# A change to a kernel

A Trainium2 kernel in Tile for eight cores. Each change is traced through the code before it is run; then its result is given, and at the end why.

## The inputs

From the reference program:

~~~python
kernel_name = 'mk_adaln_d1_jaxref_r8_442876'
~~~

The reference program's inputs, by name, type and shape, before any split over the cores:

~~~text
L0_attn_X: bfloat16 [4, 1024, 128]
L0_attn_Wq: bfloat16 [128, 128]
L0_attn_bq: bfloat16 [128]
L0_attn_Wk: bfloat16 [128, 128]
L0_attn_bk: bfloat16 [128]
L0_attn_Wv: bfloat16 [128, 128]
L0_attn_bv: bfloat16 [128]
L0_attn_Wo: bfloat16 [128, 128]
L0_attn_bo: bfloat16 [128]
L0_ffn_Wqkv: bfloat16 [6, 128, 3072]
L0_ffn_q_scale: bfloat16 [6, 64]
L0_ffn_k_scale: bfloat16 [6, 64]
L0_ffn_Wo: bfloat16 [6, 1024, 128]
L0_ffn_ln_g: bfloat16 [6, 128]
L0_ffn_ln_b: bfloat16 [6, 128]
L0_ffn_W1: bfloat16 [6, 128, 682]
L0_ffn_b1: bfloat16 [6, 682]
L0_ffn_W2: bfloat16 [6, 341, 128]
L0_ffn_b2: bfloat16 [6, 128]
L0_c: bfloat16 [4, 128]
L0_wmod: bfloat16 [128, 768]
~~~

## The kernel

This version passes the check below.

~~~python
import numpy as np
import ml_dtypes
import concourse.bass as bass
from concourse import mybir
AF = mybir.ActivationFunctionType
ALU = mybir.AluOpType
bf = mybir.dt.bfloat16
f32 = mybir.dt.float32
T = 512
H = 34
W = H + T
NEG = -1e30
GROUPS = [list(range(8))]
LN_SET = "natural_log_exp_and_others"
def input_shard_spec():
    return {}
def _tables():
    half = np.arange(0, 64, 2, dtype=np.float64)
    inv = 1.0 / 10000.0 ** (half / 64)
    base = (half + 0.4 * 64) / (1.4 * 64)
    t = np.arange(-H, T, dtype=np.float64)
    ang = inv[:, None] * t[None, :]
    sc = base[:, None] ** ((t[None, :] - 239.0) / 16.0)
    tabs = np.stack([np.cos(ang) * sc, np.sin(ang) * sc, np.cos(ang) / sc, np.sin(ang) / sc])
    tabs = np.tile(tabs, (1, 4, 1)).transpose(1, 0, 2)
    kk = (np.arange(128) % 64)[:, None]
    a = np.arange(96)[None, :]
    m = np.where((kk <= a) & (a <= kk + 32), 0.0, NEG)
    mask = np.tile(m, (1, 4))
    a = np.arange(33)[None, :]
    m = np.where((kk < 33) & (kk - 32 <= a) & (a <= kk), 0.0, NEG)
    mask_h = np.tile(m, (1, 2))
    grp = np.arange(128) // 32
    sel = np.zeros((128, 4, 16))
    for w in range(2):
        for s in range(2):
            for g in range(4):
                sel[grp == g, w * 2 + s, w * 8 + s * 4 + g] = 1.0
    p = np.arange(128)
    dsel = (p[:, None] == 32 * (p[None, :] // 32) + 8) * 1.0
    cst = np.concatenate(
        [np.eye(128), mask, mask_h, sel.reshape(128, 64), np.full((128, 128), 1.0 / 128), np.eye(128) - 1.0 / 128, dsel], axis=1
    )
    selb = np.zeros((16, 4, 128))
    for w in range(2):
        for s in range(2):
            for g in range(4):
                selb[w * 8 + s * 4 + g, w * 2 + s, grp == g] = 1.0
    b = ml_dtypes.bfloat16
    return (
        np.ascontiguousarray(tabs.astype(b)),
        np.ascontiguousarray(cst.astype(b)),
        np.ascontiguousarray(selb.reshape(16, 512).astype(b)),
    )
def kernel(tc, ins, outs):
    nc = tc.nc
    V, A, G, PE = nc.vector, nc.scalar, nc.gpsimd, nc.tensor
    pid = nc.partition_id()
    odd = pid % 2
    tabs_np, cst_np, selb_np = _tables()
    tabs_d = nc.inline_tensor(tabs_np, name="k_tabs")
    cst_d = nc.inline_tensor(cst_np, name="k_cst")
    selb_d = nc.inline_tensor(selb_np, name="k_selb")
    flag_np = np.zeros((8, 128), np.float32)
    flag_np[1::2] = 1.0
    flag_d = nc.inline_tensor(flag_np, name="k_flag")
    X = ins["L0_attn_X"].rearrange("b s d -> (b s) d")
    with (
        tc.sbuf_pool(name="wts", bufs=1) as wp,
        tc.sbuf_pool(name="keep", bufs=1) as kp,
        tc.psum_pool(name="big", bufs=3) as big,
        tc.psum_pool(name="small", bufs=2) as small,
        tc.manual_schedule(engines={mybir.EngineType.PE, mybir.EngineType.Activation}),
    ):
        def bigt(name):
            return big.tile([128, 2, 512], f32, name=name, tag="big")
        def smallt(name, shape=(128, 512), dt=f32):
            return small.tile(list(shape), dt, name=name, tag="small")
        A.preload_act_table_set(LN_SET)
        sp, gq = nc.sync, nc.gpsimd
        early = tc.sbuf_pool(name="early", bufs=1)
        prep = early.__enter__()
        Xt = prep.tile([128, 8, 128], bf, name="Xt")
        cst = kp.tile([128, 128 + 384 + 66 + 64 + 384], bf, name="cst")
        wat = prep.tile([128, 4, 128], bf, name="wat")
        wmod = prep.tile([128, 768], bf, name="wmod")
        bv_row = prep.tile([1, 128], bf, name="bv_row")
        R = prep.tile([128, 128], bf, name="R")
        R2 = prep.tile([128, 128], bf, name="R2")
        V.memset(R[:], 0.0)
        V.memset(R2[:], 0.0)
        nc.scalar.dma_start(out=cst[:], in_=cst_d[:, :])
        sp.dma_start(out=Xt[:, 0:4, :], in_=X[bass.ds(pid * 512, 512), :].rearrange("(p t) d -> p t d", t=4))
        nc.scalar.dma_start(
            out=Xt[:, 4:8, :],
            in_=X[bass.ds((pid // 2) * 1024 + (1 - odd) * 512, 512), :].rearrange("(p t) d -> p t d", t=4),
        )
        for i, nm in enumerate(("Wq", "Wk", "Wv", "Wo")):
            sp.dma_start(out=wat[:, i, :], in_=ins["L0_attn_" + nm][:, :])
        ident = cst[:, 0:128]
        mask = cst[:, 128:512]
        mask_h = cst[:, 512:578]
        sel = cst[:, 578:642].rearrange("p (k m) -> p k m", k=4)
        mean_w = cst[:, 642:770]
        center = cst[:, 770:898]
        dsel = cst[:, 898:1026]
        rows, o, n0 = {}, 0, None
        def put(name, n):
            nonlocal o
            rows[name] = o
            o += n
            if n0 is None:
                return R[o - n : o, :]
            return R2[o - n - n0 : o - n0, :]
        b1 = ins["L0_ffn_b1"]
        c_row = put("c", 1)
        gq.dma_start(out=c_row, in_=ins["L0_c"][bass.ds(pid // 2, 1), :])
        for nm in ("bq", "bk"):
            src = ins["L0_attn_" + nm].rearrange("(u g e) -> u g e", u=4, g=4)
            gq.dma_start(out=put(nm, 4).rearrange("u (g e) -> u g e", g=4)[:, :, 0:8], in_=src)
        gq.dma_start(out=put("bo", 1), in_=ins["L0_attn_bo"].rearrange("(o d) -> o d", o=1))
        gq.dma_start(out=bv_row[:], in_=ins["L0_attn_bv"].rearrange("(o d) -> o d", o=1))
        sp.dma_start(out=wmod[:], in_=ins["L0_wmod"][:, :])
        n0 = o
        tabs = kp.tile([128, 4, W], bf, name="tabs")
        sp.dma_start(out=tabs[:], in_=tabs_d[:, :, :])
        selb = kp.tile([16, 4, 128], bf, name="selb")
        sp.dma_start(out=selb[:], in_=selb_d[:, :].rearrange("k (w m) -> k w m", w=4))
        flag = kp.tile([128, 1], f32, name="flag")
        gq.dma_start(out=flag[:], in_=flag_d[bass.ds(pid, 1), :].rearrange("o p -> p o"))
        wv_all = wp.tile([128, 6, 1024], bf, name="wv_all")
        wo_all = wp.tile([128, 6, 8, 128], bf, name="wo_all")
        w1_all = wp.tile([128, 6, 682], bf, name="w1_all")
        w2_all = wp.tile([128, 6, 3, 128], bf, name="w2_all")
        wqk = []
        def load_wqk(l):
            t_ = wp.tile([128, 2048], bf, name="wstage", bufs=1)
            sp.dma_start(out=t_[:], in_=ins["L0_ffn_Wqkv"][l, :, 0:2048])
            t2_ = wp.tile([128, 2, 4, 2, 4, 32], bf, name="wqk", bufs=3)
            for w in range(2):
                G.tensor_copy(
                    t2_[:, w].rearrange("d u a g e -> d u g a e"),
                    t_[:, 1024 * w : 1024 * w + 1024].rearrange("d (u g a e) -> d u g a e", u=4, g=4, a=2),
                )
            wqk.append(t2_)
        sp.dma_start(out=w1_all[:], in_=ins["L0_ffn_W1"].rearrange("l d f -> d l f"))
        load_wqk(0)
        sp.dma_start(out=wv_all[:], in_=ins["L0_ffn_Wqkv"][:, :, 2048:3072].rearrange("l d f -> d l f"))
        sp.dma_start(out=wo_all[:], in_=ins["L0_ffn_Wo"].rearrange("l (c p) d -> p l c d", p=128))
        for l in range(6):
            sp.dma_start(out=w2_all[:, l, 0:2, :], in_=ins["L0_ffn_W2"][l, 0:256, :].rearrange("(c p) d -> p c d", p=128))
        sp.dma_start(out=w2_all[0:85, :, 2, :], in_=ins["L0_ffn_W2"][:, 256:341, :].rearrange("l p d -> p l d"))
        sp.dma_start(out=put("lng", 6), in_=ins["L0_ffn_ln_g"][:, :])
        sp.dma_start(out=put("lnb", 6), in_=ins["L0_ffn_ln_b"][:, :])
        sp.dma_start(out=put("b2", 6), in_=ins["L0_ffn_b2"][:, :])
        for nm, src in (("qs", "L0_ffn_q_scale"), ("ks", "L0_ffn_k_scale")):
            for ab in range(2):
                dst = put(f"{nm}{ab}", 6)
                for g in range(4):
                    sp.dma_start(out=dst[:, 32 * g : 32 * g + 32], in_=ins[src][:, 32 * ab : 32 * ab + 32])
        for c in range(3):
            for nm, off in (("b1a", 0), ("b1g", 341)):
                n = min(128, 341 - c * 128)
                sp.dma_start(out=put(f"{nm}{c}", 6)[:, 0:n], in_=b1[:, off + c * 128 : off + c * 128 + n])
        for l in range(1, 6):
            load_wqk(l)
        nrows = o
        vec = kp.tile([128, nrows], f32, name="vec")
        ps = smallt("ps_vec0", (128, 128), bf)
        PE.transpose(ps[:], R[:], ident)
        V.tensor_copy(vec[:, 0:n0], ps[:, 0:n0])
        def load_vec():
            ps = smallt("ps_vec1", (128, 128), bf)
            PE.transpose(ps[:], R2[:], ident)
            V.tensor_copy(vec[:, n0:nrows], ps[:, 0 : nrows - n0])
        def vcol(name, i=0, n=1):
            return vec[:, rows[name] + i : rows[name] + i + n]
        eps = kp.tile([128, 1], f32, name="eps")
        V.memset(eps[:], 1e-5)
        ones1 = kp.tile([1, 128], bf, name="ones1")
        V.memset(ones1[:], 1.0)
        nqs = kp.tile([128, 12], f32, name="nqs")
        with tc.sbuf_pool(name="mod", bufs=1) as mp:
            e_ = mp.tile([128, 1], f32, name="e_")
            A.activation(e_[:], vcol("c"), AF.Exp, scale=-1.0)
            V.tensor_scalar(e_[:], e_[:], 1.0, None, op0=ALU.add)
            V.reciprocal(e_[:], e_[:])
            sf = mp.tile([128, 1], f32, name="sf")
            V.tensor_tensor(sf[:], vcol("c"), e_[:], op=ALU.mult)
            sc_ = mp.tile([128, 3], bf, name="sc_")
            for j in range(3):
                V.tensor_copy(sc_[:, j : j + 1], sf[:])
                if j < 2:
                    V.tensor_tensor(sf[:], sf[:], sc_[:, j : j + 1], op=ALU.subtract)
            mod = kp.tile([128, 6], f32, name="mod")
            ps = smallt("ps_mod", (128, 6, 3))
            for j in range(6):
                PE.matmul(ps[:, j, :], wmod[:, 128 * j : 128 * j + 128], sc_[:], start=True, stop=True)
            V.tensor_reduce(mod[:], ps[:], op=ALU.add, axis=mybir.AxisListType.X)
            V.tensor_scalar(mod[:, 1:2], mod[:, 1:2], 1.0, None, op0=ALU.add)
            V.tensor_scalar(mod[:, 4:5], mod[:, 4:5], 1.0, None, op0=ALU.add)
            for j in (2, 5):
                sg = mp.tile([128, 1], f32, name=f"sg{j}")
                ab_ = mp.tile([128, 1], f32, name=f"ab{j}")
                V.tensor_scalar(sg[:], mod[:, j : j + 1], 0.0, 2.0, op0=ALU.is_ge, op1=ALU.mult)
                V.tensor_scalar(sg[:], sg[:], -1.0, None, op0=ALU.add)
                V.tensor_scalar(ab_[:], mod[:, j : j + 1], -1.0, None, op0=ALU.mult)
                V.tensor_tensor(ab_[:], ab_[:], mod[:, j : j + 1], op=ALU.max)
                V.tensor_scalar(ab_[:], ab_[:], 0.25, None, op0=ALU.max)
                V.tensor_tensor(mod[:, j : j + 1], sg[:], ab_[:], op=ALU.mult)
            gabo = kp.tile([128, 1], f32, name="gabo")
            V.tensor_tensor(gabo[:], mod[:, 2:3], vcol("bo"), op=ALU.mult)
        sa, ca1, ga, sb_, cb1, gb = (mod[:, j : j + 1] for j in range(6))
        X1 = kp.tile([128, T], f32, name="X1res")
        rall = kp.tile([128, 6 * 64], f32, name="rall")
        rng_a = kp.tile([128, 4, 2], f32, name="rng_a")
        with tc.sbuf_pool(name="att", bufs=1) as ap, tc.sbuf_pool(name="attp", bufs=4) as app:
            st = ap.tile([128, 8, 6], f32, name="st")
            mv = ap.tile([128, 8, 2], f32, name="mv")
            for k in range(8):
                V.bn_stats(st[:, k, :], Xt[:, k, :])
            for k in range(8):
                V.bn_aggr(mv[:, k, :], st[:, k, :])
            rs = ap.tile([128, 8], f32, name="rs")
            A.activation(rs[:], mv[:, :, 1], AF.Ln, bias=eps[:])
            A.activation(rs[:], rs[:], AF.Exp, scale=-0.5)
            xn = ap.tile([128, 8, 128], bf, name="xn")
            for k in range(8):
                V.tensor_scalar(xn[:, k, :], Xt[:, k, :], mv[:, k, 0:1], rs[:, k : k + 1], op0=ALU.subtract, op1=ALU.mult)
            hT = ap.tile([128, 1024], bf, name="hT")
            for m in range(2):
                ps = smallt("ps_hT", (128, 4, 128), bf)
                for k in range(4):
                    PE.transpose(ps[:, k, :], xn[:, 4 * m + k, :], ident)
                V.tensor_scalar(
                    hT[:, 512 * m : 512 * m + 512].rearrange("d (p t) -> d t p", t=4), ps[:], ca1, sa, op0=ALU.mult, op1=ALU.add
                )
            xTb = ap.tile([128, T], f32, name="xTb")
            ps = smallt("ps_xT", (128, 4, 128), bf)
            for k in range(4):
                PE.transpose(ps[:, k, :], Xt[:, k, :], ident)
            V.tensor_scalar(xTb[:].rearrange("d (p t) -> d t p", t=4), ps[:], gabo[:], None, op0=ALU.add)
            wpad = ap.tile([128, 2, 4, 4, 32], bf, name="wpad")
            G.memset(wpad[:], 0.0)
            wopad = ap.tile([128, 4, 4, 32], bf, name="wopad")
            G.memset(wopad[:], 0.0)
            G.tensor_copy(wopad[:, :, :, 0:8], wat[:, 3, :].rearrange("d (u g e) -> d u g e", u=4, g=4))
            wvT = ap.tile([128, 128], bf, name="wvT")
            woT = ap.tile([128, 4, 128], bf, name="woT")
            ps = smallt("ps_w", (128, 3, 128), bf)
            for i in range(3):
                PE.transpose(ps[:, i, :], wat[:, i, :], ident)
            for i in (1, 0):
                V.tensor_copy(wpad[:, i, :, :, 0:8], ps[:, i, :].rearrange("d (u g e) -> d u g e", u=4, g=4))
            V.tensor_copy(wvT[:], ps[:, 2, :])
            QT = ap.tile([128, 4, 512], bf, name="QT")
            KT = ap.tile([128, 4, 1024], bf, name="KT")
            VA = ap.tile([128, 8, 16, 32], bf, name="VA")
            G.memset(VA[:], 0.0)
            G.memset(VA[:, :, :, 8:9], 1.0)
            oT = ap.tile([128, 4, 512], bf, name="oT")
            acc = {}
            pm = {}
            def proj_k(u, m):
                ps = smallt("ps_k")
                PE.matmul(ps[:], wpad[:, 1, u].rearrange("d g e -> d (g e)"), hT[:, 512 * m : 512 * m + 512], start=True, stop=True)
                V.tensor_scalar(KT[:, u, 512 * m : 512 * m + 512], ps[:], vcol("bk", u), None, op0=ALU.add)
            def proj_q(u):
                ps = smallt("ps_q")
                PE.matmul(ps[:], wpad[:, 0, u].rearrange("d g e -> d (g e)"), hT[:, 0:512], start=True, stop=True)
                V.tensor_scalar(QT[:, u, :], ps[:], vcol("bq", u), None, op0=ALU.add)
            def proj_v(m):
                ps = smallt("ps_v", (128, 4, 128))
                for k in range(4):
                    kb = 4 * m + k
                    PE.matmul(ps[:, k, :], hT[:, 128 * kb : 128 * kb + 128], wvT[:], start=True, stop=False)
                    PE.matmul(ps[:, k, :], ones1[:], bv_row[:], start=False, stop=True)
                V.tensor_copy(VA[:, 4 * m : 4 * m + 4, :, 0:8], ps[:].rearrange("p k (h e) -> p k h e", h=16))
            def scores(u, kb):
                sc = [bigt("sca"), bigt("scb")]
                for g in range(4):
                    r0 = slice(32 * g, 32 * g + 8)
                    PE.matmul(sc[g // 2][:, g % 2, :], KT[r0, u, 128 * kb : 128 * kb + 128], QT[r0, u, :], start=True, stop=True, tile_position=(32 * g, 0))
                for i in range(2):
                    p_ = app.tile([128, 2, 512], bf, name="pm", bufs=6)
                    A.activation(p_[:], sc[i][:], AF.Exp, scale=1.0 / float(np.sqrt(8.0)))
                    pm[u, kb, i] = p_
            def values(u, kb):
                if kb == 0:
                    acc[u] = smallt("acc")
                for g in range(4):
                    PE.matmul(
                        acc[u][32 * g : 32 * g + 32, :], VA[:, kb, 4 * u + g, :], pm[u, kb, g // 2][:, g % 2, :],
                        start=(kb == 0), stop=(kb == 7), tile_position=(0, 32 * g), skip_group_check=True,
                    )
            accS, accH = {}, {}
            def finish_a(u):
                a_ = accS[u] = app.tile([128, 512], f32, name="accS", bufs=2)
                V.tensor_copy(a_[:], acc[u][:])
                h_ = accH[u] = app.tile([128, 2, 512], bf, name="accH", bufs=2)
                V.tensor_copy(h_[:, 0, :], a_[:])
                V.tensor_tensor(h_[:, 1, :], a_[:], h_[:, 0, :], op=ALU.subtract)
            def finish_b(u):
                ps = smallt("ps_den")
                for i in range(2):
                    PE.matmul(ps[:], dsel, accH[u][:, i, :], start=(i == 0), stop=(i == 1))
                rec = app.tile([128, 512], f32, name="rec", bufs=2)
                V.reciprocal(rec[:], ps[:])
                V.tensor_tensor(oT[:, u, :], accS[u][:], rec[:], op=ALU.mult)
                V.tensor_reduce(rng_a[:, u, 0:1], rec[:], op=ALU.max, axis=mybir.AxisListType.X)
                V.tensor_reduce(rng_a[:, u, 1:2], rec[:], op=ALU.min, axis=mybir.AxisListType.X)
            if True:
                proj_k(0, 0)
                proj_q(0)
                steps = [(u, kb) for u in range(4) for kb in range(8)]
                scores(*steps[0])
                proj_k(0, 1)
                for k, (u, kb) in enumerate(steps):
                    if k + 1 < 32:
                        scores(*steps[k + 1])
                    if k == 0:
                        proj_v(0)
                    values(u, kb)
                    if k == 2:
                        proj_v(1)
                    if u < 3 and kb in (3, 4, 5):
                        (lambda: proj_k(u + 1, 0), lambda: proj_k(u + 1, 1), lambda: proj_q(u + 1))[kb - 3]()
                    if kb == 7:
                        finish_a(u)
                    if u > 0 and kb == 0:
                        finish_b(u - 1)
                    if k == 12:
                        ps = smallt("ps_wo4", (128, 4, 128), bf)
                        for i in range(4):
                            PE.transpose(ps[:, i, :], wopad[:, i].rearrange("d g e -> d (g e)"), ident)
                        V.tensor_copy(woT[:], ps[:])
                    if k == 19:
                        load_vec()
                        V.tensor_scalar(nqs[:, 0:6], vcol("qs1", 0, 6), -1.0, None, op0=ALU.mult)
                        V.tensor_scalar(nqs[:, 6:12], vcol("ks1", 0, 6), -1.0, None, op0=ALU.mult)
                    if k == 20:
                        lnb_b = kp.tile([128, 6], bf, name="lnb_b")
                        V.tensor_copy(lnb_b[:], vcol("lnb", 0, 6))
                    if k == 26:
                        ps = smallt("ps_b1", (128, 6, 6))
                        for c in range(3):
                            n = min(128, 341 - 128 * c)
                            for ag in range(2):
                                f0 = 341 * ag + 128 * c
                                for l in range(6):
                                    PE.matmul(ps[0:n, 2 * c + ag, l : l + 1], w1_all[:, l, f0 : f0 + n], lnb_b[:, l : l + 1], start=True, stop=True)
                        for c in range(3):
                            n = min(128, 341 - 128 * c)
                            dst = vcol(f"b1a{c}", 0, 12)[0:n]
                            V.tensor_tensor(dst, dst, ps[0:n, 2 * c : 2 * c + 2, :].rearrange("p a l -> p (a l)"), op=ALU.add)
                        for l in range(6):
                            G.tensor_scalar(w1_all[:, l, :], w1_all[:, l, :], vcol("lng", l), 1.0, op0=ALU.mult, op1=ALU.mult)
                finish_b(3)
                ps = smallt("ps_x1")
                for u in range(4):
                    PE.matmul(ps[:], woT[:, u, :], oT[:, u, :], start=(u == 0), stop=(u == 3))
                V.scalar_tensor_tensor(X1[:], ps[:], ga, xTb[:], op0=ALU.mult, op1=ALU.add)
        early.__exit__(None, None, None)
        with (
            tc.sbuf_pool(name="st2", bufs=2) as s2,
            tc.sbuf_pool(name="wk", bufs=3) as wk,
            tc.sbuf_pool(name="wk1", bufs=1) as w1p,
        ):
            def ln_rstd(ps_, n):
                sq_ = wk.tile([128, n], bf, name="lnsq", tag="lnsq", bufs=1)
                A.activation(sq_[:], ps_, AF.Square)
                pv_ = smallt("ps_var", (128, n))
                PE.matmul(pv_[:], mean_w, sq_[:], start=True, stop=True)
                lv = wk.tile([128, n], f32, name="lnv", tag="lnv", bufs=1)
                A.activation(lv[:], pv_[:], AF.Ln, bias=eps[:])
                A.activation(lv[:], lv[:], AF.Exp, scale=-0.5)
                return lv
            every = [kp.tile([128, 8, H], bf, name=f"every{i}") for i in range(2)]
            def exchange(tail, l):
                ev = every[l % 2]
                with tc.collective(replica_groups=GROUPS, shared_outs=[ev[:]], sems=1) as cc:
                    cc.remote_dma_broadcast_einops(ev[:], tail[:], remote_sem=cc.sems[0], repeat="R p f -> S p R f")
                    cc.wait_inc(cc.sems[0], 16, acquire=[ev[:]])
                return ev
            x = s2.tile([128, T], f32, name="x")
            x1b = wk.tile([128, T], bf, name="x1b", bufs=1)
            V.tensor_copy(x1b[:], X1[:])
            ps = smallt("ps_mean")
            PE.matmul(ps[:], mean_w, x1b[:], start=True, stop=True)
            xc = wk.tile([128, T], f32, name="xc", bufs=1)
            V.tensor_tensor(xc[:], X1[:], ps[:], op=ALU.subtract)
            rstd = ln_rstd(xc[:], T)
            V.tensor_tensor(xc[:], xc[:], rstd[:], op=ALU.mult)
            V.tensor_scalar(x[:], xc[:], cb1, sb_, op0=ALU.mult, op1=ALU.add)
            tail = s2.tile([128, H], bf, name="tail")
            V.tensor_copy(tail[:], x[:, T - H : T])
            ev = exchange(tail, 0)
            xs = s2.tile([128, W], bf, name="xs")
            A.copy(xs[0:64, H : H + T], x[0:64, :])
            V.tensor_copy(xs[64:128, H + 1 : H + T], x[64:128, 0 : T - 1])
            vtile, vhalo = [], []
            for i in range(2):
                if i == 0:
                    vt = kp.tile([128, 8, 8, 66], bf, name=f"V{i}")
                    G.memset(vt[:, :, :, 64:66], 1.0)
                vh = kp.tile([128, 8, 66], bf, name=f"VH{i}")
                G.memset(vh[:, :, 64:66], 1.0)
                G.tensor_scalar(vh[:, :, 64:66], vh[:, :, 64:66], flag[:], None, op0=ALU.mult)
                vtile.append(vt)
                vhalo.append(vh)
            flag64 = kp.tile([128, 64], bf, name="flag64")
            G.memset(flag64[:], 1.0)
            G.tensor_scalar(flag64[:], flag64[:], flag[:], None, op0=ALU.mult)
            K = w1p.tile([128, 4, 2, T], bf, name="K")
            Q = w1p.tile([128, 4, 2, 32 + T], bf, name="Q")
            KH = w1p.tile([128, 4, 2, H], bf, name="KH")
            attnT = w1p.tile([128, 8, T], bf, name="attnT", tag="attnT")
            P, ropes = {}, {}
            TCs, TSs = {}, {}
            def tables(l):
                TC = TCs[l] = s2.tile([128, 2, 2, W], bf, name="TC")
                TS = TSs[l] = s2.tile([128, 2, 2, W], bf, name="TS")
                for w, nm in ((0, "qs"), (1, "ks")):
                    for ab in range(2):
                        G.tensor_scalar(TC[:, w, ab, :], tabs[:, 2 * w, :], vcol(f"{nm}{ab}", l), 1.0, op0=ALU.mult, op1=ALU.mult)
                    G.tensor_scalar(TS[:, w, 0, :], tabs[:, 2 * w + 1, :], nqs[:, 6 * w + l : 6 * w + l + 1], 1.0, op0=ALU.mult, op1=ALU.mult)
                    G.tensor_scalar(TS[:, w, 1, :], tabs[:, 2 * w + 1, :], vcol(f"{nm}0", l), 1.0, op0=ALU.mult, op1=ALU.mult)
            tables(0)
            vt, vh = vtile[0], vhalo[0]
            def layer(l, x, xs, ev):
                def wview(w, u, ab):
                    return wqk[l][:, w, u, ab].rearrange("d g e -> d (g e)")
                TC, TS = TCs.pop(l), TSs.pop(l)
                slot = ev[:, bass.ds((pid // 2) * 2, 1), :].rearrange("p o f -> p (o f)")
                V.tensor_scalar(xs[64:128, 1 : H + 1], slot[64:128, :], flag[64:128], 1.0, op0=ALU.mult, op1=ALU.mult)
                V.tensor_scalar(xs[0:64, 1:H], slot[0:64, 1:H], flag[0:64], 1.0, op0=ALU.mult, op1=ALU.mult)
                xm = xs[:, H:W]
                sqs = {}
                def dest(u, w):
                    return Q[:, u, :, 32 : 32 + T] if w == 0 else K[:, u, :, :]
                Es = {}
                def unit(u, w):
                    ps = bigt("ps_qk")
                    for ab in range(2):
                        PE.matmul(ps[:, ab, :], wview(w, u, ab), xm, start=True, stop=True)
                    e = Es[u, w] = wk.tile([128, 2, 512], bf, name="E", bufs=6)
                    A.copy(e[:], ps[:])
                    sq = sqs[u, w] = wk.tile([128, 2, 512], bf, name="sq", bufs=4)
                    if u == 3:
                        A.activation(sq[:], ps[:], AF.Square)
                    elif u == 0:
                        V.tensor_tensor(sq[:], e[:], e[:], op=ALU.mult)
                    else:
                        G.tensor_tensor(sq[:], e[:], e[:], op=ALU.mult)
                def rope(u):
                    for w in range(2):
                        e = Es.pop((u, w))
                        t1 = wk.tile([128, 2, 512], bf, name="t1", bufs=2)
                        V.tensor_tensor(t1[:], e[:], TC[:, w, :, H:W], op=ALU.mult)
                        t2 = wk.tile([128, 2, 512], bf, name="t2", bufs=2)
                        for ab in range(2):
                            V.tensor_tensor(t2[:, ab, :], e[:, 1 - ab, :], TS[:, w, ab, H:W], op=ALU.mult)
                        V.tensor_tensor(dest(u, w), t1[:], t2[:], op=ALU.add)
                def vproj(j):
                    ps = smallt("ps_vj")
                    c0 = 1 if j < 0 else H + 64 * j
                    wv = wv_all[:, l].rearrange("d (a s f) -> d a s f", a=2, s=2)
                    for s in range(2):
                        PE.matmul(ps[64 * s : 64 * s + 64, :], xs[:, c0 : c0 + 64], wv[:, :, s, :], start=True, stop=True, tile_position=(0, 64 * s))
                    pv3 = ps[:].rearrange("p (h d) -> p h d", h=8)
                    if j < 0:
                        A.mul(vh[:, :, 0:64], pv3, flag[:])
                    else:
                        A.copy(vt[:, j, :, 0:64], pv3)
                def norms(pp):
                    ssp = smallt("ssp", (16, 512))
                    for s in range(2):
                        for w in range(2):
                            for ab in range(2):
                                PE.matmul(
                                    ssp[:], sel[:, 2 * w + s, :], sqs[2 * pp + s, w][:, ab, :],
                                    start=(s == 0 and w == 0 and ab == 0), stop=(s == 1 and w == 1 and ab == 1),
                                )
                    mx = wk.tile([16, 512], f32, name="mx", bufs=1)
                    V.tensor_scalar(mx[:], ssp[:], 1e-24, None, op0=ALU.max)
                    A.activation(mx[:], mx[:], AF.Ln, scale=float(2.0**32))
                    nn = wk.tile([16, 512], bf, name="nn", bufs=2)
                    A.activation(nn[:], mx[:], AF.Exp, scale=-0.5)
                    return nn
                nbss = {}
                def spread(pp, nn):
                    for s in range(2):
                        nb = bigt("nb")
                        for w in range(2):
                            PE.matmul(nb[:, w, :], selb[:, 2 * w + s, :], nn[:], start=True, stop=True)
                        nbs = nbss[pp, s] = wk.tile([128, 2, 512], bf, name="nbs", bufs=3)
                        A.mul(nbs[:], nb[:], float(2.0**16))
                def scale(pp):
                    for s in range(2):
                        u = 2 * pp + s
                        nbs = nbss.pop((pp, s))
                        for w in range(2):
                            d_ = dest(u, w)
                            V.tensor_tensor(d_, d_, nbs[:, w : w + 1, :].to_broadcast([128, 2, 512]), op=ALU.mult)
                EH = wk.tile([128, 2, 4, 2, 33], bf, name="EH", bufs=1)
                def halo_unit():
                    psh = bigt("psh")
                    for w in range(2):
                        for u in range(4):
                            for ab in range(2):
                                PE.matmul(psh[:, w, 33 * (2 * u + ab) : 33 * (2 * u + ab) + 33], wview(w, u, ab), xs[:, 1:H], start=True, stop=True)
                    A.copy(EH[:].rearrange("p w u a f -> p w (u a f)"), psh[:, :, 0:264])
                    sqh = wk.tile([128, 2, 4, 2, 33], bf, name="sqh", bufs=1)
                    G.tensor_tensor(sqh[:], EH[:], EH[:], op=ALU.mult)
                    return sqh
                def halo_norm(sqh):
                    ssh = smallt("ssh", (16, 2, 33))
                    for pp in range(2):
                        for s in range(2):
                            for w in range(2):
                                for ab in range(2):
                                    PE.matmul(
                                        ssh[:, pp, :], sel[:, 2 * w + s, :], sqh[:, w, 2 * pp + s, ab, :],
                                        start=(s == 0 and w == 0 and ab == 0), stop=(s == 1 and w == 1 and ab == 1),
                                    )
                    mxh = wk.tile([16, 2, 33], f32, name="mxh", bufs=1)
                    V.tensor_scalar(mxh[:], ssh[:], 1e-24, None, op0=ALU.max)
                    A.activation(mxh[:], mxh[:], AF.Ln, scale=float(2.0**32))
                    nnh = wk.tile([16, 2, 33], bf, name="nnh", bufs=1)
                    A.activation(nnh[:], mxh[:], AF.Exp, scale=-0.5)
                    return nnh
                def halo_scale(nnh):
                    nbh = smallt("nbh", (128, 2, 4, 33))
                    for w in range(2):
                        for u in range(4):
                            PE.matmul(nbh[:, w, u, :], selb[:, 2 * w + u % 2, :], nnh[:, u // 2, :], start=True, stop=True)
                    nbhs = wk.tile([128, 2, 4, 33], bf, name="nbhs", bufs=1)
                    A.mul(nbhs[:], nbh[:], float(2.0**16))
                    for ab in range(2):
                        G.tensor_tensor(EH[:, :, :, ab, :], EH[:, :, :, ab, :], nbhs[:], op=ALU.mult)
                    t1h = wk.tile([128, 2, 4, 2, 33], bf, name="t1h", bufs=1)
                    t2h = wk.tile([128, 2, 4, 2, 33], bf, name="t2h", bufs=1)
                    for w in range(2):
                        f = slice(32, 33) if w == 0 else slice(0, 33)
                        n = 1 if w == 0 else 33
                        tf = slice(1 + f.start, 1 + f.stop)
                        for ab in range(2):
                            G.tensor_tensor(
                                t1h[:, w, :, ab, f], EH[:, w, :, ab, f], TC[:, w, ab : ab + 1, tf].to_broadcast([128, 4, n]), op=ALU.mult
                            )
                            G.tensor_tensor(
                                t2h[:, w, :, ab, f], EH[:, w, :, 1 - ab, f], TS[:, w, ab : ab + 1, tf].to_broadcast([128, 4, n]), op=ALU.mult
                            )
                        dst = Q[:, :, :, 31:32] if w == 0 else KH[:, :, :, 0:33]
                        G.tensor_tensor(dst, t1h[:, w, :, :, f], t2h[:, w, :, :, f], op=ALU.add)
                def scores(pp, i):
                    sc = [bigt("sc0"), bigt("sc1")]
                    for g in range(4):
                        PE.matmul(sc[g // 2][:, g % 2, 0:384], ident, mask, start=True, stop=False, skip_group_check=True)
                    for jj in range(4):
                        j = 4 * i + jj
                        n = 96 if j < 7 else 64
                        for ab in range(2):
                            for s in range(2):
                                for g in range(4):
                                    r0 = slice(32 * g, 32 * g + 32)
                                    PE.matmul(
                                        sc[g // 2][64 * s : 64 * s + 64, g % 2, 96 * jj : 96 * jj + n],
                                        K[r0, 2 * pp + s, ab, 64 * j : 64 * j + 64],
                                        Q[r0, 2 * pp + s, ab, 32 + 64 * j : 32 + 64 * j + n],
                                        start=False, stop=True, tile_position=(32 * g, 64 * s), skip_group_check=True,
                                    )
                    for gp in range(2):
                        p = wk.tile([128, 2, 4, 96], bf, name="P", bufs=8)
                        A.activation(p[:].rearrange("p i j q -> p i (j q)"), sc[gp][:, :, 0:384], AF.Exp, scale=8.0)
                        P[pp, i, gp] = p
                def pblk(pp, g, j):
                    return P[pp, j // 4, g // 2][:, g % 2, j % 4, :]
                PH = wk.tile([128, 4, 2, 33], bf, name="PH", bufs=2)
                def halo_scores():
                    sc = [bigt("sch0"), bigt("sch1")]
                    for g in range(4):
                        PE.matmul(sc[g // 2][:, g % 2, 0:66], ident, mask_h, start=True, stop=False, skip_group_check=True)
                    for pp in range(2):
                        for ab in range(2):
                            for s in range(2):
                                for g in range(4):
                                    r0 = slice(32 * g, 32 * g + 32)
                                    PE.matmul(
                                        sc[g // 2][64 * s : 64 * s + 33, g % 2, 33 * pp : 33 * pp + 33],
                                        KH[r0, 2 * pp + s, ab, 0:33], Q[r0, 2 * pp + s, ab, 31:64],
                                        start=False, stop=True, tile_position=(32 * g, 64 * s), skip_group_check=True,
                                    )
                    for gp in range(2):
                        A.activation(PH[:, 2 * gp : 2 * gp + 2].rearrange("p i a q -> p i (a q)"), sc[gp][:, :, 0:66], AF.Exp, scale=8.0)
                attns = {}
                def values(t, pp):
                    if pp == 0:
                        attns[t] = wk.tile([128, 16, 64], bf, name="attn", bufs=4)
                    pv = bigt("pv")
                    def mm(s, out, lt, rh, pos, start=False):
                        PE.matmul(out, lt, rh, start=start, stop=True, tile_position=pos, skip_group_check=True)
                    for s in range(2):
                        hs = slice(64 * s, 64 * s + 64)
                        mm(s, pv[:, s, 260:261], ident[hs, :], cst[hs, 0:1], (64 * s, 0), True)
                    for j, dq, q0, q1 in ((2 * t, 0, 0, 96), (2 * t + 1, 64, 0, 64), (2 * t - 1, 0, 64, 96)):
                        for g in range(4):
                            hh = 4 * pp + g
                            for s in range(2):
                                hs = slice(64 * s, 64 * s + 64)
                                out = pv[dq : dq + q1 - q0, s, 65 * g : 65 * g + 65]
                                if j < 0:
                                    hs = slice(64 * s, 64 * s + 33)
                                    mm(s, out, PH[hs, g, pp, 1:33], vh[hs, hh, 0:65], (64 * s, 0))
                                else:
                                    mm(s, out, pblk(pp, g, j)[hs, q0:q1], vt[hs, j, hh, 0:65], (64 * s, dq))
                    pv4 = pv[:, :, 0:260].rearrange("p s (g d) -> p s g d", g=4)
                    b0 = 64 * l + 16 * t + 8 * pp
                    rec = rall[:, b0 : b0 + 8].rearrange("p (s g) -> p s g", s=2)
                    V.reciprocal(rec, pv4[:, :, :, 64])
                    V.tensor_tensor(
                        attns[t][:, 8 * pp : 8 * pp + 8, :].rearrange("p (s g) d -> p s g d", s=2),
                        pv4[:, :, :, 0:64], rec.unsqueeze(3).to_broadcast([128, 2, 4, 64]), op=ALU.mult,
                    )
                def flip(t):
                    ps = smallt("ps_at", (128, 8, 128), bf)
                    at = attns.pop(t)[:].rearrange("p h d -> p (h d)")
                    for c in range(8):
                        PE.transpose(ps[:, c, :], at[:, 128 * c : 128 * c + 128], ident)
                    A.copy(attnT[:, :, 128 * t : 128 * t + 128], ps[:])
                x1 = s2.tile([128, T], f32, name="x1", bufs=1)
                xs2 = s2.tile([128, T], bf, name="xs2", bufs=1)
                def query_m1():
                    nh = bigt("nh")
                    for k2 in (0, 4):
                        for pp in range(2):
                            for g in range(4):
                                for s in range(2):
                                    h0 = 64 * s
                                    col = 2 * pp + g // 2
                                    q0 = 64 * (g % 2)
                                    p1 = PH[h0 : h0 + 33, g, pp, 0:1]
                                    lt = vh[h0 : h0 + 33, 4 * pp + g, 0:64] if k2 == 0 else flag64[h0 : h0 + 33, :]
                                    PE.matmul(nh[q0 : q0 + 64, s, k2 + col : k2 + col + 1], lt, p1, start=True, stop=True, tile_position=(h0, q0), skip_group_check=True)
                    rh = wk.tile([128, 2, 4], f32, name="rh", bufs=1)
                    V.tensor_scalar(rh[:], nh[:, :, 4:8], 1e-30, None, op0=ALU.max)
                    V.reciprocal(rh[:], rh[:])
                    aTh = wk.tile([128, 4, 2], bf, name="aTh", bufs=1)
                    V.tensor_tensor(aTh[:].rearrange("p c s -> p s c"), nh[:, :, 0:4], rh[:], op=ALU.mult)
                    return aTh
                def wo_m1(aTh):
                    ps = smallt("ps_wh", (128, 1))
                    for c in range(8):
                        pp, s, gg = c // 4, (c // 2) % 2, c % 2
                        PE.matmul(ps[:], wo_all[:, l, c, :], aTh[:, 2 * pp + gg, s : s + 1], start=(c == 0), stop=(c == 7))
                    V.tensor_tensor(xs2[64:128, 0:1], ps[64:128, :], xs[64:128, H : H + 1], op=ALU.add)
                def wo_half(hf):
                    c0, c1 = 256 * hf, 256 * hf + 256
                    ps = smallt("ps_wo", (128, 256))
                    for c in range(8):
                        PE.matmul(ps[:], wo_all[:, l, c, :], attnT[:, c, c0:c1], start=(c == 0), stop=(c == 7))
                    V.tensor_tensor(x1[:, c0:c1], ps[:], x[:, c0:c1], op=ALU.add)
                    d1 = min(c1, T - 1)
                    A.copy(xs2[64:128, c0 + 1 : d1 + 1], x1[64:128, c0:d1])
                    V.tensor_copy(xs2[0:64, c0:c1], x1[0:64, c0:c1])
                xnew = s2.tile([128, T], f32, name="x")
                xsn = s2.tile([128, W], bf, name="xs")
                def ln():
                    ps = smallt("ps_xc")
                    PE.matmul(ps[:], center, xs2[:], start=True, stop=True)
                    rstd = ln_rstd(ps[:], T)
                    hn = wk.tile([128, T], bf, name="hn", bufs=1)
                    V.tensor_tensor(hn[:], ps[:], rstd[:], op=ALU.mult)
                    return hn
                def ff_up(hn):
                    us, pss = [], []
                    for c in range(3):
                        n = min(128, 341 - 128 * c)
                        ps = bigt("ps_f")
                        for ag in (1, 0):
                            f0 = 341 * ag + 128 * c
                            PE.matmul(ps[0:n, ag, :], w1_all[:, l, f0 : f0 + n], hn[:], start=True, stop=True)
                        gl = wk.tile([128, T], bf, name="gl", bufs=2)
                        A.activation(gl[0:n, :], ps[0:n, 1, :], AF.Gelu, bias=vcol(f"b1g{c}", l)[0:n])
                        uu = wk.tile([128, T], bf, name="uu", bufs=3)
                        V.scalar_tensor_tensor(uu[0:n, :], ps[0:n, 0, :], vcol(f"b1a{c}", l)[0:n], gl[0:n, :], op0=ALU.add, op1=ALU.mult)
                        us.append((uu, n))
                    return us
                def ff_down(us):
                    ps = smallt("ps_w2")
                    for c, (uu, n) in enumerate(us):
                        PE.matmul(ps[:], w2_all[0:n, l, c, :], uu[0:n, :], start=(c == 0), stop=(c == 2))
                    b2 = vcol("b2", l)
                    def put(dst, a, b):
                        V.scalar_tensor_tensor(dst, ps[:, a:b], b2, x1[:, a:b], op0=ALU.add, op1=ALU.add)
                    nxt = None
                    if l < 5:
                        tail = s2.tile([128, H], bf, name="tail")
                        put(tail[:], T - H, T)
                        nxt = exchange(tail, l + 1)
                    put(xnew[:], 0, T)
                    if l < 5:
                        A.copy(xsn[64:128, H + 1 : H + T], xnew[64:128, 0 : T - 1])
                        V.tensor_copy(xsn[0:64, H : H + T], xnew[0:64, :])
                    return nxt
                for u in (0, 1):
                    unit(u, 0)
                    unit(u, 1)
                rope(0)
                vproj(1)
                unit(2, 0)
                unit(2, 1)
                rope(1)
                nn0 = norms(0)
                rope(2)
                unit(3, 0)
                unit(3, 1)
                vproj(2)
                sqh = halo_unit()
                spread(0, nn0)
                scale(0)
                vproj(3)
                nn1 = norms(1)
                rope(3)
                nnh = halo_norm(sqh)
                vproj(0)
                spread(1, nn1)
                scale(1)
                scores(0, 0)
                halo_scale(nnh)
                vproj(4)
                vproj(5)
                scores(0, 1)
                vproj(6)
                vproj(7)
                vproj(-1)
                values(1, 0)
                scores(1, 0)
                values(2, 0)
                scores(1, 1)
                halo_scores()
                values(3, 0)
                values(1, 1)
                values(0, 0)
                values(0, 1)
                flip(1)
                aTh = query_m1()
                flip(0)
                values(2, 1)
                wo_m1(aTh)
                values(3, 1)
                flip(2)
                wo_half(0)
                flip(3)
                wo_half(1)
                hn = ln()
                A.preload_act_table_set("gelu_and_others")
                us = ff_up(hn)
                if l < 5:
                    A.preload_act_table_set(LN_SET)
                nxt = ff_down(us)
                if l < 5:
                    tables(l + 1)
                return xnew, xsn, nxt
            for l in range(6):
                x, xs, ev = layer(l, x, xs, ev)
            y = s2.tile([128, T], bf, name="y", bufs=1)
            V.scalar_tensor_tensor(y[:], x[:], gb, X1[:], op0=ALU.mult, op1=ALU.add)
            fin = s2.tile([128, 512], bf, name="fin", bufs=1)
            ps = smallt("ps_y", (128, 4, 128), bf)
            yv = y[:].rearrange("d (p t) -> d t p", t=4)
            for k in range(4):
                PE.transpose(ps[:, k, :], yv[:, k, :], ident)
            V.tensor_copy(fin[:], ps[:].rearrange("p k d -> p (k d)"))
            allv = w1p.tile([128, 8, 512], bf, name="allv", tag="attnT")
            with tc.collective(replica_groups=GROUPS, shared_outs=[allv[:]], sems=1) as cc:
                cc.remote_dma_broadcast_einops(allv[:], fin[:], remote_sem=cc.sems[0], repeat="R p f -> S p R f")
                cc.wait_inc(cc.sems[0], 16, acquire=[allv[:]])
            nc.sync.dma_start(
                out=outs[0].rearrange("b s d -> (b s) d").rearrange("(r p t) d -> p r (t d)", r=8, p=128), in_=allv[:]
            )
~~~

## The check

Each version is built for the chip and then run in the instruction-level simulator with its race detector on. The run must end, and the outputs must be finite and agree with the reference within bounds. A version can fail by a data race, a semaphore race, a deadlock, NaN or inf, wrong values, a read of memory that it has not written, or a refusal by the build. The simulator fills memory that was never written with NaN and refuses most reads of bytes that still belong to an earlier tile. Tile gives a tile its slot at its first write; tiles of one tag take their slots in the order in which the code first writes them, while other ready work may be reordered; a deadlock over slots is found when the kernel is built. The race detector takes semaphore waits and drains, with what follows from them, as order. Queue order serves between TensorE's matmuls and transposes, except in the row-tile case below; on another engine it does not order a compute instruction's write after an earlier compute instruction's read, whatever the distance. It also counts as data races, when nothing orders them, two engines on one PSUM bank and 32-partition quadrant, reads included; two matmuls from different row tiles of one tiling mode into one bank and quadrant; and two Pool instructions in which different Q7 cores both read or both write the same 16 partitions, the cores being counted from each operand's start partition. A wait on an engine's compute instruction covers its earlier compute instructions. Most reads of SBUF or PSUM bytes last written under another tensor's name are refused, padding included.

## Change 1, to the kernel above

~~~diff
--- before.py
+++ after.py
@@ -162,7 +162,7 @@
             for nm, off in (("b1a", 0), ("b1g", 341)):
                 n = min(128, 341 - c * 128)
                 sp.dma_start(out=put(f"{nm}{c}", 6)[:, 0:n], in_=b1[:, off + c * 128 : off + c * 128 + n])
-        for l in range(1, 6):
+        for l in range(1, 3):
             load_wqk(l)
         nrows = o
         vec = kp.tile([128, nrows], f32, name="vec")
@@ -459,7 +459,7 @@
                         V.tensor_tensor(t1[:], e[:], TC[:, w, :, H:W], op=ALU.mult)
                         t2 = wk.tile([128, 2, 512], bf, name="t2", bufs=2)
                         for ab in range(2):
-                            V.tensor_tensor(t2[:, ab, :], e[:, 1 - ab, :], TS[:, w, ab, H:W], op=ALU.mult)
+                            (G if u == 3 else V).tensor_tensor(t2[:, ab, :], e[:, 1 - ab, :], TS[:, w, ab, H:W], op=ALU.mult)
                         V.tensor_tensor(dest(u, w), t1[:], t2[:], op=ALU.add)
                 def vproj(j):
                     ps = smallt("ps_vj")
@@ -703,40 +703,38 @@
                         A.copy(xsn[64:128, H + 1 : H + T], xnew[64:128, 0 : T - 1])
                         V.tensor_copy(xsn[0:64, H : H + T], xnew[0:64, :])
                     return nxt
-                for u in (0, 1):
+                for u in range(4):
                     unit(u, 0)
                     unit(u, 1)
-                rope(0)
+                    if u < 2:
+                        rope(u)
                 vproj(1)
-                unit(2, 0)
-                unit(2, 1)
-                rope(1)
+                vproj(2)
+                sqh = halo_unit()
                 nn0 = norms(0)
                 rope(2)
-                unit(3, 0)
-                unit(3, 1)
-                vproj(2)
-                sqh = halo_unit()
+                vproj(3)
+                vproj(4)
                 spread(0, nn0)
+                nn1 = norms(1)
                 scale(0)
-                vproj(3)
-                nn1 = norms(1)
                 rope(3)
-                nnh = halo_norm(sqh)
+                vproj(5)
                 vproj(0)
                 spread(1, nn1)
                 scale(1)
-                scores(0, 0)
-                halo_scale(nnh)
-                vproj(4)
-                vproj(5)
-                scores(0, 1)
                 vproj(6)
                 vproj(7)
                 vproj(-1)
+                scores(0, 0)
+                nnh = halo_norm(sqh)
+                halo_scale(nnh)
+                scores(0, 1)
+                if l < 3:
+                    load_wqk(l + 3)
                 values(1, 0)
+                values(2, 0)
                 scores(1, 0)
-                values(2, 0)
                 scores(1, 1)
                 halo_scores()
                 values(3, 0)
~~~

### Trace

1. The diff, hunk by hunk.
   - Setup: `for l in range(1, 6)` becomes `range(1, 3)`. Touches tags `wstage` (bufs=1) and `wqk` (bufs=3) and the list `wqk`.
   - `rope`: for u == 3 the two `t2` products move from Vector to Pool. Touches `e`, `TS`, `t2` (bufs=2).
   - Layer schedule: all eight `unit` calls now precede `norms(0)`, with `vproj(1)`, `vproj(2)` and `halo_unit()` also before it. Touches `E` (bufs=6), `sq` (bufs=4), PSUM tags `big` (3 slots) and `small` (2 slots).
   - The same hunk moves `norms(1)`, `halo_norm`, `halo_scale` and the remaining `vproj` calls, adds `load_wqk(l + 3)` for l < 3, and puts `values(2, 0)` before `scores(1, 0)`.

2. Weight loads. After setup the list holds wqk[0], wqk[1], wqk[2] in three slots. Layer 0 appends index 3, layer 1 index 4, layer 2 index 5; layers 3 to 5 append nothing. `wview` reads `wqk[l]`, so layer 3 finds index 3 and layer 5 finds index 5.
   Could a load wait on a reader that comes after it? Load 3 reuses wqk[0]'s slot. Its readers are `unit` and `halo_unit` of layer 0, all written before the load. `wstage` has one slot, freed by the two Pool copies of the previous load. This closes on those readers standing earlier in the code.

3. `rope(3)` on Pool: `G.tensor_tensor(t2[:, ab, :], e[:, 1 - ab, :], TS[:, w, ab, H:W])`. All operands are bf16 in SBUF, so Pool's lack of a PSUM port is not touched. Both products cover 128 partitions from start 0, so each Q7 core stays in its own 16 partitions. `e` was written by `A.copy` and TS by Pool, both as tracked tiles. Vector's following add reads `t2` as a tracked tile. Nothing is left open here.

4. The `E` slots with eight units. Written order: (0,0), (0,1), `rope(0)`, (1,0), (1,1), `rope(1)`, (2,0), (2,1), (3,0), (3,1). Six slots hold the first six. (3,0) needs E(0,0) released. Its readers are the Vector square for u == 0 and `rope(0)`, neither of which waits for anything later. E(0,1) is likewise freed. `E` is enough.

5. The `sq` slots. `sq = sqs[u, w] = wk.tile([128, 2, 512], bf, name="sq", bufs=4)`. Slot use in written order:
   - sq(0,0), sq(0,1): slots 0 and 1, written by Vector.
   - sq(1,0), sq(1,1): slots 2 and 3, written by Pool.
   - sq(2,0): a fifth tile, written by Pool, needs a release.
   - sq(2,1), then sq(3,0), sq(3,1); the last two are written by `A.activation(sq[:], ps[:], AF.Square)`.
   The only readers of the first four are in `norms(0)`: `sqs[2 * pp + s, w]` with pp = 0, s = 0, 1, w = 0, 1. Thus no slot is freed until matmuls of `norms(0)` run on TensorE. sq(2,0), sq(2,1), sq(3,0) and sq(3,1) all wait for that.
   Before the change `norms(0)` stood after unit 2 and before unit 3. Only the two Pool squares waited, and nothing `norms(0)` needed was behind them. The question is what it needs now.

6. The Activation order. `tc.manual_schedule(engines={mybir.EngineType.PE, mybir.EngineType.Activation})` names PE and Activation, so on those two the written order is taken as the order. The Trainium skill also states that ScalarE's queue is strict FIFO. Activation in layer 0, from unit 2:
   - `A.copy` E(2,0), `A.copy` E(2,1),
   - `A.copy` E(3,0), then Square into sq(3,0),
   - `A.copy` E(3,1), then Square into sq(3,1),
   - `A.copy(vt[:, 1, :, 0:64], pv3)`, then the same for j = 2,
   - `A.copy(EH...)`.
   Square into sq(3,0) cannot start before `norms(0)` frees a slot (step 5). Both `vproj` copies therefore wait behind it.

7. The TensorE order. Units (2,0) to (3,1), then `vproj(1)`, `vproj(2)`, `halo_unit`, `norms(0)`.
   Does TensorE reach `norms(0)`? `big`: with three slots, (2,1), (3,0) and (3,1) take one each. Slot (2,1) is freed by `A.copy` E(2,1), which is ahead of the blocked Square, because u == 2 squares from `e` and not from `ps`. So `psh` gets that slot, and `halo_unit` can issue its matmuls.
   `small`: `smallt` has two slots. `ps_vj` for j = 1 takes one and `ps_vj` for j = 2 the other. In layer 0 the earlier users `ps_mean` and `ps_var` are read by Vector and Activation work written earlier, so they are released.
   `norms(0)` starts with `ssp = smallt("ssp", (16, 512))`, the third tile of that run. Its first matmul needs the `ps_vj` of j = 1 released, and that tile's one reader is `A.copy(vt[:, j, :, 0:64], pv3)`.

8. Closing the chain:
   - first matmul of `norms(0)` waits for the `small` slot of `vproj(1)`;
   - that slot waits for the `vproj(1)` copy on Activation;
   - the copy stands behind Square into sq(3,0);
   - the Square waits for an `sq` slot;
   - the slot waits for `norms(0)`.
   Could another route release something? Vector and Pool may be reordered, but neither reads `ps_vj`, and neither can free the first four `sq` tiles while their reader `norms(0)` has not run. Could sq(3,0) overtake sq(2,0)? That would not help, since no slot is free at all. The cycle holds for every order of the free engines, already in layer 0.

9. The remaining places, briefly.
   - `nbs` has three slots. The fourth tile, from `spread(1)`, waits for `scale(0)` on Vector, which depends only on ropes 0 and 1 and the first `nbs` tiles.
   - `nn` has two slots for two tiles per layer.
   - `values(2, 0)` covers j = 4, 5, 3: P[0,1] and P[0,0] exist, and `vproj` 3, 4, 5 stand earlier.
   - P has eight slots for the eight tiles of a layer.
   - `halo_norm` reads `sqh`, whose single slot is written in `halo_unit`.
   - `halo_scale` writes KH and the Q column 31 before `halo_scores`.
   None of these adds a fault.

10. Weighing. The one finding is the cycle of steps 5 to 8. It involves four `sq` slots, two `small` slots and the fixed orders on TensorE and Activation, and it is independent of timing. It rests on the manual schedule keeping written order on those two engines, which the `manual_schedule` line says by its engine set. The forecast is a deadlock over slots, most likely found when the kernel is built, before any value or race can be judged.

Verdict before the run: it deadlocks (chance of passing: 4 in 100).

### Result

The version deadlocked.

~~~text
concourse.bass_interp.DeadlockException: Deadlock detected!
Tile TC_3048 (needed by I-3050, InstTensorScalarPtr from kernel.py::425) is waiting for a slot of tag 'TC' (without tag= or offset=, a tile's tag is its name) of pool 'st2' (bufs=2); all of that tag's slots are held by TC_1014, TC_2031.
Tile TS_3049 (needed by I-3052, InstTensorScalarPtr from kernel.py::426) is waiting for a slot of tag 'TS' (without tag= or offset=, a tile's tag is its name) of pool 'st2' (bufs=2); all of that tag's slots are held by TS_1015, TS_2032.
Tile sq_1089 (needed by I-1090, InstTensorTensor from kernel.py::454) is waiting for a slot of tag 'sq' (without tag= or offset=, a tile's tag is its name) of pool 'wk' (bufs=4); all of that tag's slots are held by sq_1037, sq_1044, sq_1063, sq_1070.
Tile ssp_1140 (needed by I-1141, InstMatmult from kernel.py::480) is waiting for a slot of tag 'small' of pool 'small' (bufs=2); all of that tag's slots are held by ps_vj_1112, ps_vj_1116.
Tile wstage_3477 (needed by I-3478, InstDMACopy from kernel.py::138) is waiting for a slot of tag 'wstage' (without tag= or offset=, a tile's tag is its name) of pool 'wts' (bufs=1); all of that tag's slots are held by wstage_2460.
Tile wqk_2462 (needed by I-2463, InstTensorCopy from kernel.py::141) is waiting for a slot of tag 'wqk' (without tag= or offset=, a tile's tag is its name) of pool 'wts' (bufs=3); all of that tag's slots are held by wqk_1445, wqk_193, wqk_198.
If the tiles on a line above must be live at the same time, raise bufs= for their tag or give some of them another tag.
Core 0, ins I-1097, InstTensorTensor from kernel.py::454 deadlocked waiting for instruction I-1090, InstTensorTensor from kernel.py::454 to start in instruction I-1097
Core 0, ins I-1104, InstActivation from kernel.py::450 deadlocked waiting for instruction I-1097, InstTensorTensor from kernel.py::454 to start in instruction I-1104
[cut]
~~~

## Trying a fix

Steps 5 to 8 found it: `sq_1089` is sq(2,0), the four holders `sq_1037` to `sq_1070` belong to units 0 and 1, and `ssp_1140` of `norms(0)` waits behind `ps_vj_1112` and `ps_vj_1116`. `norms(0)` must precede unit 3; four more `sq` slots would cost 8 KiB per partition.

~~~diff
--- before.py
+++ after.py
@@ -709,8 +709,9 @@
                     if u < 2:
                         rope(u)
+                    elif u == 2:
+                        nn0 = norms(0)
                 vproj(1)
                 vproj(2)
                 sqh = halo_unit()
-                nn0 = norms(0)
                 rope(2)
                 vproj(3)
~~~

The matmuls of `norms(0)` now stand ahead of both `vproj` calls and need only the squares of units 0 and 1, so they free all four `sq` slots before a Square of unit 3 is due. `norms(1)` frees them again for the next layer. No space is added. The remaining risk is a fault that the deadlock hid, in the Pool products of `rope(3)`, the late halo work or the weight loads inside the layers; none shows in the code. Chance of passing: 88 in 100.

The patched version passed the check.

The run confirms that the patch cures the build's deadlock; the patched version was not run on a chip. "`norms(0)` must precede unit 3" is too strong. By the slot counts, unit 3 may be written first if `norms(0)` stands before `vproj(2)`: `ssp` then finds a `small` slot without a `vproj` copy, and the blocked Squares wait only for matmuls that can run. Moving unit 3's two Squares alone behind `norms(0)`, reading `e[:]`, would be another place to mend. The first was not run. The patch gives up that part of the change, all eight `unit` calls before `norms(0)`. The Pool products and in-layer loads passed together, none tested alone.

## Why change 1 failed

The deciding rule is that a slot returns only after its tile's last reader, while `manual_schedule` keeps written order on TensorE and Activation. It comes from the slot counts, the engine set in the code and the build's message. Before the change, unit 3 and `vproj(2)` stood after `norms(0)`, so neither of unit 3's Squares stood ahead of it. The waits of TC, TS, `wstage` and `wqk` are likely consequences.

On a chip. The build stops while the instructions are being ordered, so no program exists and nothing reaches a chip.

The trace in hindsight. Steps 5 to 8 decided it, and those steps hold. Step 6 took the `manual_schedule` line to mean written order on Activation; I-1104 waiting for I-1097 agrees with the tile order, though the copies behind it fall in the cut part. Step 9's clearances are not tested by the failing run. The patched version keeps those schedule lines, with `norms(0)` placed before unit 3, and its pass agrees with them as a whole, not one by one. No second fault showed.

To carry over. When calls are moved ahead of the consumer that frees a tag's slots, count the tiles first written before that consumer against `bufs`. Then check whether a blocked write on an engine kept in written order stands ahead of work that the consumer needs, here a copy that frees its PSUM slot.
